# A change to a kernel

A Trainium2 kernel in raw Bass. Each change is traced through the code before it is run; then its result is given, and at the end why.

## The inputs

From the reference program:

~~~python
kernel_name = 'mk_conv_preact_d1_conv_nchw128_13a5b9'
~~~

The reference program's inputs, by name, type and shape:

~~~text
x: float32 [2, 128, 256, 256]
L0_conv_D: float32 [1, 128]
L0_conv_A_re0: float32 [128, 64]
L0_conv_A_im0: float32 [128, 64]
L0_conv_C_re0: float32 [2, 128, 64]
L0_conv_C_im0: float32 [2, 128, 64]
L0_conv_log_dt0: float32 [128]
L0_conv_A_re1: float32 [128, 64]
L0_conv_A_im1: float32 [128, 64]
L0_conv_C_re1: float32 [2, 128, 64]
L0_conv_C_im1: float32 [2, 128, 64]
L0_conv_log_dt1: float32 [128]
~~~

## The kernel

This version passes the check below. Parts that the changes do not touch are left out, as marked.

~~~python
import math
from contextlib import ExitStack
import concourse.bass as bass
from concourse import mybir
ALU = mybir.AluOpType
ACT = mybir.ActivationFunctionType
AX = mybir.AxisListType
F32 = mybir.dt.float32
F16 = mybir.dt.float16
I32 = mybir.dt.int32
P = 128
B, C, L = 2, 128, 256
N = 64
GC = 4
G = C // GC
UNITS = G * B
PAIRS = UNITS * 2
LOW, HIGH = 32, 8
ENT = LOW + HIGH
PART = 16
# ... lines 21 to 32 left out
Z_SCALE = 2.0 ** -15
# ... lines 34 to 37 left out
TWO_PI = 2.0 * math.pi
# ... lines 39 to 43 left out
SPLIT_LEAD = 3
# ... lines 45 to 49 left out
def conv_block(nc, x, D, params, coefs, out):
# ... lines 51 to 54 left out
    with ctx:
        def sb(name, shape, dt=F32, where=ctx):
            return where.enter_context(nc.sbuf_tensor(name, shape, dt))
        def pb(name, shape, where=ctx):
            return where.enter_context(nc.psum_tensor(name, shape, F32))
        def sem(name):
            return ctx.enter_context(nc.semaphore(name))
        x_sb = sb("x_sb", [P, 8, GC, 2 * L])
        W = sb("W", [P, 2, GC * 4, W_COLS], F16)
        d_bc = sb("d_bc", [P, C])
        y_bc = sb("y_bc", [P, C])
        ones = sb("ones", [P, P])
        eps_gn = sb("eps_gn", [P, 1])
        bst = sb("bst", [P, 2, 2, GC, 6])
        st = sb("st", [P, 2, 6])
        negm = sb("negm", [P, 2, 2])
        sq = sb("sq", [P, 2, 2])
# ... lines 72 to 76 left out
        t_coef = sb("t_coef", [P, 4, 2, 2, GC])
        turned = sb("turned", [P, 14, P])
        ident = sb("ident", [P, P])
# ... lines 80 to 83 left out
        ang = sb("ang", [P, 2, ENT * 2 * PART])
        osc = sb("osc", [P, 2, ENT * 2 * PART])
        g_a = sb("g_a", [P, 2, 2 * HIGH * 2 * PART])
        g_b = sb("g_b", [P, 2, 2 * HIGH * 2 * PART])
        krow = sb("krow", [P, 2 * HIGH, LOW])
        v16 = sb("v16", [P, 2, 2 * L], F16)
        l1 = sb("l1", [P, 1])
        rl1 = sb("rl1", [P, 1])
        l1_diag = sb("l1_diag", [P, P])
        y_half = sb("y_half", [P, PART])
        u_sb = sb("u_sb", [P, 4, 4, 2, P])
        xh = sb("xh", [P, 4, 4, 2, P], F16)
        xl = sb("xl", [P, 4, 4, 2, P], F16)
# ... lines 97 to 103 stand in the diff
        dt_pow = sb("dt_pow", [P, 2], where=gen)
        th = sb("th", [P, 2, 2 * N], where=gen)
        tau = sb("tau", [P, 2, 2 * N], where=gen)
        turns = sb("turns", [P, 2, 2 * N], where=gen)
        em = sb("em", [P, 2 * N], where=gen)
        ep = sb("ep", [P, 2 * N], where=gen)
        sin1 = sb("sin1", [P, 2 * N], where=gen)
# ... lines 111 to 131 stand in the diff
        gen_ps = pb("gen_ps", [P, 512])
        s_par = sem("modes_loaded")
        s_c = sem("coefficients_loaded")
        s_dbc = sem("d_broadcast")
        s_const = sem("constants_ready")
        s_dconst = sem("vector_constants_ready")
        s_v = sem("vector_chain")
        s_dt = sem("dt_ready")
        s_xz = sem("xz_ready")
        s_sqr = sem("squares_of_a_ready")
        s_tau = sem("tau_ready")
# ... lines 143 to 152 stand in the diff
        g_ang = sem("angles_ready")
        g_whole = sem("whole_turns_ready")
        g_frac = sem("fractions_ready")
        g_sine = sem("sines_ready")
        g_expo = sem("exponents_ready")
        g_mod = sem("moduli_ready")
        g_tab = sem("tables_ready")
        g_swap = sem("exchanged_in_psum")
        g_ga = sem("g_a_ready")
# ... lines 162 to 176 left out
        agg_done = sem("agg_done")
        stat_ps = sem("partition_sums_in_psum")
        negm_done = sem("negm_done")
        dev_done = sem("dev_done")
# ... lines 181 to 195 left out
        def x_pair(n):
            c = 2 * (n % 2)
            return x_sb[:, n // 2 % 8, c:c + 2, :]
# ... lines 199 to 201 left out
            return 2 * gg + 2 if gg < 2 else gg + 4
        def table(buf, c, i):
            return flat(buf, c, i).rearrange("p (e a h) -> p e a h", a=2, h=PART)
        def flat(buf, c, i):
            lo, hi = PIECES[i]
# ... lines 207 to 214 stand in the diff
            lo, hi = PIECES[i]
            rows = slice(2, 4) if i == 0 else slice(0, 2)
            return of_part(rows, c, hi - lo), per_entry(slice(0, HIGH) if i == 0 else slice(lo - HIGH, hi - HIGH))
        def exponent_operands(c, i):
            lo, hi = PIECES[i]
            return of_part(slice(4, 6), c, hi - lo), per_entry(
                slice(LOW, LOW + HIGH) if i == 0 else slice(lo - HIGH, hi - HIGH))
        def factor(c, kind, k):
            r = 6 + 4 * kind + 2 * k
            return of_part(slice(r, r + 2), c, HIGH)
        def g_of(buf, c):
            return buf[:, c % 2, :].rearrange("p (k e a h) -> p k e a h", k=2, e=HIGH, a=2)
        swapped = gen_ps[:, 0:HIGH * 2 * PART].rearrange("p (e a h) -> p e a h", e=HIGH, a=2)
        def timetable(j):
            for c in range(1, PARTS):
                at, r = (SECOND, j) if c == 1 else (LATER, j - THIRD_BEGINS - PART * (c - 2))
# ... lines 231 to 236 left out
        def _(sp):
            sp.dma_start(a_in[:, :], params).then_inc(s_par, 16)
            def load_x(U):
                sp.dma_start(x_sb[:, U % 8], x_v[U % 2, U // 2]).then_inc(x_loaded[U % 8], 16)
            def w_rows(g, first, last):
                return bass.AP(v_dram, (g * GC * 4 + first) * (2 * L),
                               [[2, P], [2 * L, last - first], [1, W_COLS]])
            def load_w(g):
                sp.dma_start(W[:, g % 2, :, :], w_rows(g, 0, GC * 4)).then_inc(w_loaded[g % 2], 16)
            def store_rows(c):
                sp.wait_ge(g_vhi, 2 * c + 2)
                sp.wait_ge(g_vlo, 2 * c + 2)
                for q in range(STRIPS):
                    ch = PART * c + PART // 2 * (q % 2)
                    sp.dma_start(v_dram.ap()[ch:ch + PART // 2, q // 2].rearrange("h l m -> h (l m)"),
                                 v16[32 * q:32 * q + PART // 2, :, :].rearrange("h l m -> h (l m)")).then_inc(g_vout, 16)
            sp.dma_start(c_in[:, :, :, :, :].rearrange("p i c a n -> p (i c a n)"), coefs).then_inc(s_c, 16)
# ... lines 254 to 267 left out
            for U in range(UNITS):
                if U + 8 < UNITS:
                    sp.wait_ge(u_done, 2 * U + 2)
                    sp.wait_ge(t_done, 2 * U + 2)
                    load_x(U + 8)
                if U:
                    sp.wait_ge(y_done, 4 * U)
                    sp.dma_start(out_v[(U - 1) % 2, (U - 1) // 2], t_sb[:, (U - 1) % 4, :, :]
                                 ).then_inc(stored[(U - 1) % 4], 16)
                if U == 6:
                    store_rows(1)
                if U % 8 == 6 and U > 6 and U // 8 + 1 < PARTS:
                    store_rows(U // 8 + 1)
                if U % 2 == 0 and U and U // 2 + 1 < G:
                    sp.wait_ge(s2_done, 4 * U)
                    if U % 8 == 6:
                        sp.wait_ge(g_vout, 16 * STRIPS * (U // 8 + 2))
                    load_w(U // 2 + 1)
            for c in (0, 2):
                sp.wait_ge(y_done, 2 * PAIRS - 2 + c)
# ... lines 288 to 291 left out
        def _(pool):
            pool.memset(ident[:, :], 0.0).then_inc(s_const, 1)
            pool.memset(ones[:, :], 1.0 / P).then_inc(s_const, 1)
# ... lines 295 to 297 left out
            pool.iota(steps[:, LOW:LOW + HIGH], pattern=[[LOW, HIGH]], base=0, channel_multiplier=0,
                      allow_small_or_imprecise_dtypes=True).then_inc(s_const, 1)
            pool.wait_ge(s_const, 5)
            pool.affine_select(out=ident[:, :], in_=ident[:, :], compare_op=ALU.not_equal, fill=1.0,
                               base=0, pattern=[[-1, P]], channel_multiplier=1).then_inc(s_const, 1)
# ... lines 303 to 328 stand in the diff
                m, r = negm[:, q, :], nw[:, q, 6:8]
                d = d_bc[:, GC * gg:GC * gg + GC].unsqueeze(1).to_broadcast([P, 2, GC])
                def wide(col):
                    return col.unsqueeze(2).to_broadcast([P, 2, GC])
                pool.wait_ge(rec_done, gg + 1)
# ... lines 334 to 337 left out
                pool.tensor_scalar(nw[:, q, 4:6], nw[:, q, 2:4], -0.5, 1.5, ALU.mult, ALU.add).then_inc(nw_done, 1)
# ... lines 339 to 343 left out
                pool.wait_ge(nw_done, gg * 6 + 6)
                pool.tensor_tensor(t_coef[:, gg % 4, 1, :, :], t_coef[:, gg % 4, 0, :, :], wide(m), ALU.mult
                                   ).then_inc(coef_done, 1)
                pool.wait_ge(coef_done, gg * 3 + 1)
                pool.tensor_scalar(t_coef[:, gg % 4, 0, :, :], t_coef[:, gg % 4, 0, :, :], 1.0, None, ALU.add
# ... lines 349 to 362 stand in the diff
                    ins = pool.tensor_scalar(t_sb[:, U % 4, c, :], x_sb[:, U % 8, c, :],
                                             t_coef[:, kk, 0, b, c:c + 1], t_coef[:, kk, 1, b, c:c + 1],
                                             ALU.mult, ALU.add)
                ins.then_inc(t_done, 1)
            def angles(c, i):
                pool.wait_ge(g_tab, 3 * c - 3)
                of, by = angle_operands(c, i)
                tt(table(ang, c, i), of, by, ALU.mult).then_inc(g_ang, 1)
            def exponents(c, i):
                pool.wait_ge(g_frac, 3 * c + i + 1)
                of, by = exponent_operands(c, i)
                tt(table(ang, c, i), of, by, ALU.mult).then_inc(g_expo, 1)
            def products(c, i):
                pool.wait_ge(g_mod, 3 * c + i + 1)
                pool.wait_ge(g_sine, 3 * c + i + 1)
                tt(flat(osc, c, i), flat(osc, c, i), flat(ang, c, i), ALU.mult).then_inc(g_tab, 1)
            def part_a(c, k):
                pool.wait_ge(g_tab, 3 * c + 1)
                pool.wait_ge(g_mode, c - 1)
                tt(g_of(g_a, c)[:, k], high(c), factor(c, 0, k), ALU.mult).then_inc(g_ga, 1)
            def part_sum(c, k):
                pool.wait_ge(g_gb, 2 * c + k + 1)
                pool.wait_ge(g_ga, 2 * c + k + 1)
                tt(g_of(g_a, c)[:, k], g_of(g_a, c)[:, k], g_of(g_b, c)[:, k], ALU.add).then_inc(g_sum, 1)
            def tables(j):
                for c, at, r in timetable(j):
# ... lines 389 to 391 left out
                        part_a(c, k)
                    for k in counted(at["sum"], r):
                        part_sum(c, k)
                    for i in counted(at["ang"], r):
                        angles(c, i)
# ... lines 397 to 424 stand in the diff
            act.activation(kw[:, 0, :], a_re, ACT.Square).then_inc(s_sqr, 1)
# ... lines 426 to 443 stand in the diff
                act.wait_ge(g_frac, 3 * c + i + 1)
                act.activation(flat(osc, c, i), flat(osc, c, i), ACT.Sin, bias=phase_2pi[:, 0:1],
                               scale=-TWO_PI).then_inc(g_sine, 1)
            def moduli(c, i):
                act.wait_ge(g_expo, 3 * c + i + 1)
                act.activation(flat(ang, c, i), flat(ang, c, i), ACT.Exp).then_inc(g_mod, 1)
            def root(gg):
                q = gg % 2
                ps = 8 * ((gg + 1) % 2)
                act.wait_ge(stat_ps, dev_count(gg))
                act.activation(ve[:, q, :], st_ps[:, ps + 4:ps + 6], ACT.Identity, bias=eps_gn[:, 0:1]
# ... lines 455 to 457 left out
            def deviation(gg):
                q = gg % 2
                means = st_ps[:, 8 * q:8 * q + 4].rearrange("p (u s) -> p u s", s=2)[:, :, 0]
                act.wait_ge(stat_ps, mean_count(gg))
                act.activation(negm[:, q, :], means, ACT.Copy, scale=-1.0).then_inc(negm_done, 1)
                act.wait_ge(negm_done, gg + 1)
                for u in range(2):
                    act.activation(sq[:, q, u:u + 1], st[:, q, 2 * u:2 * u + 1], ACT.Square,
                                   bias=negm[:, q, u:u + 1]).then_inc(dev_done, 1)
                act.wait_ge(dev_done, gg * 4 + 2)
                for u in range(2):
                    act.activation(st[:, 1 - q, 4 + u:5 + u], sq[:, q, u:u + 1], ACT.Identity,
                                   bias=st[:, q, 2 * u + 1:2 * u + 2]).then_inc(dev_done, 1)
            def split(n):
                if n >= PAIRS:
                    return
                kk, b = n // 4 % 4, n // 2 % 2
                act.wait_ge(coef_done, 3 * (n // 4) + 3)
                if n >= 4:
                    act.wait_ge(xl_done, n - 3)
                act.activation(u_sb[:, n % 4],
                               x_pair(n).rearrange("p c (s q t) -> p (c s) t q", s=2, t=2),
                               ACT.Identity, bias=u_coef[:, kk, 1, b:b + 1], scale=u_coef[:, kk, 0, b:b + 1]
                               ).then_inc(u_done, 1)
                act.wait_ge(u_done, n + 1)
                if n >= 4:
                    act.wait_ge(s1_done, n - 3)
                act.activation(xh[:, n % 4], u_sb[:, n % 4], ACT.Copy).then_inc(xh_done, 1)
            def z_hi(n):
                if n >= PAIRS:
# ... lines 488 to 491 left out
                act.activation(zh[:, n % 2], z_ps[:, n % 2].rearrange("p i (a r t) -> p (i a) t r", a=2, t=2)
                               [:, :, ::-1, ::-1], ACT.Copy, scale=Z_SCALE).then_inc(zh_done, 1)
            def tables(j):
                for c, at, r in timetable(j):
                    for i in counted(at["sine"], r):
# ... lines 497 to 535 stand in the diff
            deviation(1)
            for j in range(PAIRS):
                if j and j % 4 == 0 and j // 4 + 1 < G:
                    root(j // 4 + 1)
                split(j + SPLIT_LEAD)
# ... lines 541 to 543 left out
                if j == 2:
                    deviation(2)
                if j and j % 4 == 0 and j // 4 + 2 < G:
                    deviation(j // 4 + 2)
                tables(j)
        @block.tensor
# ... lines 550 to 560 stand in the diff
                pe.matmul(st_ps[:, 8 * q + 4:8 * q + 6], ones[:, :], st[:, q, 4:6], start=True, stop=True
# ... lines 562 to 568 stand in the diff
            def first_product(n):
                if n >= PAIRS:
                    return
                g = n // 4
# ... lines 573 to 581 left out
                for i in range(2):
                    row = 4 * (2 * (n % 2) + i)
                    for t in range(2):
                        n_mm = 0
                        for s in range(2):
                            for u, half in ((xh, 0), (xh, 1), (xl, 0)):
                                ins = pe.matmul(z_ps[:, n % 2, i, L * t:L * t + L], u[:, n % 4, 2 * i + s, t, :],
                                                W[:, g % 2, row + half, s:s + L], start=n_mm == 0, stop=n_mm == 5)
                                n_mm += 1
                ins.then_inc(s1_done, 1)
            def second_product(n):
# ... lines 593 to 596 left out
                for i in range(2):
                    row = 4 * (2 * (n % 2) + i) + 2
                    if n:
                        pe.wait_ge(y_done, 2 * n - 1 + i)
                    for s in range(2):
                        n_mm = 0
                        for t in range(2):
                            for z, half in ((zh, 0), (zh, 1), (zl, 0)):
                                ins = pe.matmul(y_ps[:, i, L * s:L * s + L], z[:, n % 2, 2 * i + t, s, :],
                                                W[:, w, row + half, t:t + L], start=n_mm == 0, stop=n_mm == 5)
                                n_mm += 1
# ... lines 608 to 614 stand in the diff
                pe.wait_ge(g_ybc, 2 * c)
                pe.matmul(gen_ps[:, 0:HIGH * 2 * PART], swap[:, :], flat(osc, c, 0), start=True, stop=True
                          ).then_inc(g_swap, 1)
            def mode_sums(c):
                half = PART // 2
                low = osc[:, c % 2, HIGH * 2 * PART:].rearrange("p (e a h) -> p e a h", a=2, h=PART)
                pe.wait_ge(g_tab, 3 * c + 3)
                pe.wait_ge(g_sum, 2 * c + 2)
                for h in range(half):
                    for q in range(STRIPS):
                        hh = half * (q % 2) + h
                        ins = pe.matmul(gen_ps[32 * q:32 * q + 32, 2 * HIGH * h:2 * HIGH * h + 2 * HIGH],
                                        low[:, :, q // 2, hh], g_of(g_a, c)[:, :, :, q // 2, hh], start=True, stop=True)
                ins.then_inc(g_mode, 1)
            def y_factor(c):
                pe.wait_ge(g_l1, 4 * c + 4)
                pe.matmul(gen_ps[:, 0:P], ones[:, :], l1_diag[:, :], start=True, stop=True).then_inc(g_yps, 1)
            def tables(j):
                for c, at, r in timetable(j):
                    if r == at["swap"]:
                        exchange(c)
                    if r == at["mode"]:
                        mode_sums(c)
# ... lines 638 to 668 stand in the diff
            for j in range(PAIRS):
                if j and j % 4 == 0 and j // 4 + 1 < G:
                    if j // 4 + 2 < G:
                        both_sums(j // 4 + 2)
                    else:
                        dev_sum(j // 4 + 1)
                first_product(j + 1)
                if j == 0:
                    dev_sum(1)
                tables(j)
                second_product(j)
                if j == 1:
                    mean_sum(2)
        @block.vector
        def _(dve):
            count = [0]
            def chain(ins):
                count[0] += 1
                ins.then_inc(s_v, 1)
                dve.wait_ge(s_v, count[0])
            def sums(n):
                if n >= PAIRS:
                    return
                U, q, u, c = n // 2, n // 4 % 2, n // 2 % 2, 2 * (n % 2)
                if c == 0:
                    dve.wait_ge(x_loaded[U % 8], 16 * (U // 8) + 16)
                for i in range(2):
                    dve.bn_stats(bst[:, q, u, c + i, :], x_sb[:, U % 8, c + i, :]).then_inc(bn_done, 1)
                if c == 2:
                    dve.wait_ge(bn_done, 2 * (n - 4) + 2)
                    dve.bn_aggr(st[:, q, 2 * u:2 * u + 2], bst[:, q, u].rearrange("p c s -> p (c s)")
                                ).then_inc(agg_done, 1)
            def root_reciprocal(gg):
                dve.wait_ge(sd_done, gg + 1)
                dve.reciprocal(r0[:, gg % 2, :], sd[:, gg % 2, :]).then_inc(rec_done, 1)
            def z_lo(n):
# ... lines 705 to 709 left out
                for s in range(2):
                    ins = dve.scalar_tensor_tensor(zl[:, k, :, s, :], z_v[:, :, 1 - s, ::-1], Z_SCALE,
                                                   zh[:, k, :, s, :], ALU.mult, ALU.subtract)
                ins.then_inc(zl_done, 1)
            def results(n):
                U, ch = n // 2, GC * (n // 4) + 2 * (n % 2)
                dve.wait_ge(t_done, n + 1)
                if n % PART == 0:
                    dve.wait_ge(g_ybc, 2 * (n // PART) + 2)
                for i in range(2):
# ... lines 720 to 722 left out
                    dve.scalar_tensor_tensor(t_v, y_v, y_bc[:, ch + i:ch + i + 1], t_v,
                                             ALU.mult, ALU.add).then_inc(y_done, 1)
            def whole_turns(c, i):
                dve.wait_ge(g_ang, 3 * c + i + 1)
                if c:
                    dve.wait_ge(g_mode, c - 1)
                dve.tensor_scalar(flat(osc, c, i), flat(ang, c, i), phase[:, 0:1], MAGIC, ALU.add, ALU.add
                                  ).then_inc(g_whole, 1)
            def fractions(c, i):
                dve.wait_ge(g_whole, 3 * c + i + 1)
                dve.scalar_tensor_tensor(flat(osc, c, i), flat(osc, c, i), MAGIC, flat(ang, c, i),
                                         ALU.subtract, ALU.subtract).then_inc(g_frac, 1)
# ... lines 735 to 737 left out
            def rows_out(c):
# ... lines 739 to 742 left out
                dve.tensor_reduce(l1[:, :], krow[:, :, :], AX.XY, ALU.add, apply_absolute_value=True).then_inc(g_l1, 1)
            forward = krow[:, 0:HIGH, :].rearrange("p m b -> p (m b)")[:, ::-1]
            backward = krow[:, HIGH:, :].rearrange("p m b -> p (m b)")
            def rows_high(c):
# ... lines 747 to 750 left out
                dve.reciprocal(rl1[:, :], l1[:, :]).then_inc(g_l1, 1)
# ... lines 752 to 756 left out
            def rows_low(c):
                for d, k in enumerate((forward, backward)):
                    dve.wait_ge(g_vhi, 2 * c + d + 1)
                    dve.scalar_tensor_tensor(v16[:, 1, L * d:L * d + L], k, rl1[:, 0:1], v16[:, 0, L * d:L * d + L],
                                             ALU.mult, ALU.subtract).then_inc(g_vlo, 1)
                dve.tensor_scalar(l1_diag[:, :], ident[:, :], l1[:, 0:1], None, ALU.mult
                                  ).then_inc(g_l1, 1)
            def y_scales(c):
                both_axes = gen_ps[:, 0:P].rearrange("p (a e h) -> p a e h", a=2, e=2)[:, :, :, 0:PART // 2]
                half = y_half[:, :].rearrange("p (e h) -> p e h", e=2)
# ... lines 767 to 788 left out
            w0, w1, w2 = (wk[:, i, :] for i in range(3))
            dve.memset(phase[0:N, :], 0.25).then_inc(s_dconst, 1)
            dve.memset(phase[N:P, :], 0.0).then_inc(s_dconst, 1)
            dve.memset(phase_2pi[0:N, :], 0.5 * math.pi).then_inc(s_dconst, 1)
            dve.memset(phase_2pi[N:P, :], 0.0).then_inc(s_dconst, 1)
            dve.memset(gen_ps[:, :], 0.0).then_inc(s_dconst, 1)
            def clamp(r, src):
                chain(dve.tensor_scalar(r, src, -87.0, 88.0, ALU.max, ALU.min))
            def exponent(k, r):
                chain(dve.tensor_scalar(k, r, 1.0 / math.log(2.0), MAGIC, ALU.mult, ALU.add))
                chain(dve.tensor_scalar(k, k, MAGIC, None, ALU.subtract))
            def remainder(k, r, part):
                chain(dve.scalar_tensor_tensor(r, k, -part, r, ALU.mult, ALU.add))
            def two_to(power, k):
                chain(dve.tensor_scalar(power.bitcast(I32), k, 127.0, float(2 ** 23), ALU.add, ALU.mult))
            def horner(res, r, f):
                if f == 5040.0:
                    ins = dve.tensor_scalar(res, r, 1.0 / f, None, ALU.mult)
                else:
                    ins = dve.scalar_tensor_tensor(res, res, 1.0 / f, r, ALU.add, ALU.mult)
                count[0] += 1
                ins.then_inc(s_v, 1)
            def horner_ready():
                dve.wait_ge(s_v, count[0])
            dve.wait_ge(s_par, 16)
            dk, dr = wk[:, 0, 0:2], wk[:, 1, 0:2]
            clamp(dr, ldt)
            exponent(dk, dr)
            remainder(dk, dr, LN2_HI)
            remainder(dk, dr, LN2_LO)
            two_to(dt_pow[:, :], dk)
            for f in (5040.0, 720.0, 120.0, 24.0, 6.0, 2.0, 1.0):
                horner(dt[:, :], dr, f)
                horner_ready()
            dve.scalar_tensor_tensor(dt[:, :], dt[:, :], 1.0, dt_pow[:, :], ALU.add, ALU.mult).then_inc(s_dt, 1)
            dve.wait_ge(s_dt, 1)
            for a in range(2):
                cols = slice(a * N, a * N + N)
                dve.tensor_scalar(th[:, 0, cols], a_im[:, cols], dt[:, a:a + 1], None, ALU.mult)
                ins = dve.tensor_scalar(th[:, 1, cols], a_im[:, cols], dt[:, a:a + 1], float(LOW), ALU.mult, ALU.mult)
            chain(ins)
            chain(dve.tensor_scalar(turns[:, :, :], th[:, :, :], 1.0 / TWO_PI, MAGIC, ALU.mult, ALU.add))
            chain(dve.tensor_scalar(turns[:, :, :], turns[:, :, :], MAGIC, None, ALU.subtract))
            chain(dve.scalar_tensor_tensor(tau[:, :, :], turns[:, :, :], -TP1, th[:, :, :], ALU.mult, ALU.add))
# ... lines 833 to 840 stand in the diff
            def exponents(i):
# ... lines 842 to 911 stand in the diff
                dve.wait_ge(g_gb, k + 1)
                dve.tensor_tensor(g_of(g_a, 0)[:, k], g_of(g_a, 0)[:, k], g_of(g_b, 0)[:, k], ALU.add).then_inc(g_sum, 1)
            rows_out(0)
            root_reciprocal(0)
# ... lines 916 to 920 left out
            for i in range(3):
                whole_turns(1, i)
            for i in range(3):
                fractions(1, i)
# ... lines 925 to 927 left out
            for j in range(PAIRS):
# ... lines 929 to 961 left out
~~~

## The check

Each version is built for the chip and then run in the instruction-level simulator with its race detector on. The run must end, and the outputs must be finite and agree with the reference within bounds. A version can fail by a data race, a semaphore race, a deadlock, NaN or inf, wrong values, a read of memory that it has not written, or a refusal by the build. The simulator fills memory that was never written with NaN and refuses most reads of bytes that still belong to an earlier tile.

## Change 1, to the kernel above

~~~diff
--- before.py
+++ after.py
@@ -97,7 +97,7 @@
         zh = sb("zh", [P, 2, 4, 2, P], F16)
         zl = sb("zl", [P, 2, 4, 2, P], F16)
         gen = ExitStack()
-        srcs = sb("srcs", [P, 14, N], where=gen)
+        srcs = sb("srcs", [P, 14, 2, N], where=gen)
         a_in = sb("a_in", [P, 4 * N + 2], where=gen)
         c_in = sb("c_in", [P, 2, 2, 2, N], where=gen)
         dt = sb("dt", [P, 2], where=gen)
@@ -111,21 +111,21 @@
         sinh = sb("sinh", [P, 2 * N], where=gen)
         sinh2 = sb("sinh2", [P, 2 * N], where=gen)
         wk = sb("wk", [P, 3, 2 * N], where=gen)
-        kw = sb("kw", [P, 6, 2 * N], where=gen)
-        kc = sb("kc", [P, 6, 2, 2 * N], where=gen)
+        kw = sb("kw", [P, 12, 2 * N], where=gen)
+        kc = sb("kc", [P, 4, 2, 2 * N], where=gen)
+        xz = sb("xz", [P, 2 * N], where=gen)
         gen.close()
         t_sb = sb("t_sb", [P, 4, GC, 2 * L])
         a_re = a_in[:, 0:2 * N]
         a_im = a_in[:, 2 * N:4 * N]
         ldt = a_in[:, 4 * N:4 * N + 2]
-        xz = srcs[:, 4:6, :].rearrange("p a n -> p (a n)")
         genp = ExitStack()
-        p_turn = pb("p_turn", [N, 2, 512], where=genp)
-        p_kturn = pb("p_kturn", [N, 2, 512], where=genp)
+        p_turn = pb("p_turn", [P, 2, 512], where=genp)
+        p_kturn = pb("p_kturn", [P, 2, 512], where=genp)
         genp.close()
         z_ps = pb("z_ps", [P, 2, 2, 512])
         genq = ExitStack()
-        p_first = pb("p_first", [N, 14, PART], where=genq)
+        p_first = pb("p_first", [P, 2, 512], where=genq)
         genq.close()
         y_ps = pb("y_ps", [P, 2, 512])
         st_ps = pb("st_ps", [P, 512])
@@ -143,10 +143,11 @@
         s_k = sem("pool_mode_chain")
         s_sin = sem("mode_sines_ready")
         s_ksrc = sem("k_sources_ready")
+        s_kdup = sem("k_sources_doubled")
         s_turn = sem("turned_in_psum")
         s_turned = sem("turned_in_sbuf")
         s_first = sem("first_turned_in_psum")
-        s_firsted = sem("first_turned_in_sbuf")
+        s_firsted = sem("first_k_imaginary_in_sbuf")
         s_kturn = sem("k_turned_in_psum")
         s_kturned = sem("k_turned_in_sbuf")
         s_as = sem("scalar_statistics_chain")
@@ -207,8 +208,12 @@
             return buf[:, c % 2, lo * 2 * PART:hi * 2 * PART]
         def high(c):
             return table(osc, c, 0)
+        def first_rows(rows):
+            bank, r = (0, rows.start) if rows.start < 6 else (1, rows.start - 6)
+            return p_first[:, bank, PART * r:PART * r + 2 * PART].rearrange("p (a h) -> p a h", a=2)
         def of_part(rows, c, e):
-            return turned[:, rows, PART * c:PART * c + PART].unsqueeze(1).to_broadcast([P, e, 2, PART])
+            of = turned[:, rows, PART * c:PART * c + PART] if c or rows.start >= 10 else first_rows(rows)
+            return of.unsqueeze(1).to_broadcast([P, e, 2, PART])
         def per_entry(cols):
             return steps[:, cols].unsqueeze(2).unsqueeze(3).to_broadcast([P, cols.stop - cols.start, 2, PART])
         def angle_operands(c, i):
@@ -303,26 +308,10 @@
             pool.wait_ge(s_const, 6)
             pool.tensor_copy(swap[:, 0:N], ident[:, N:P]).then_inc(s_const, 1)
             pool.tensor_copy(swap[:, N:P], ident[:, 0:N]).then_inc(s_const, 1)
-            count = [0]
-            def after(*instructions):
-                for ins in instructions:
-                    ins.then_inc(s_k, 1)
-                count[0] += len(instructions)
-                pool.wait_ge(s_k, count[0])
             def tt(out, a, b, op):
                 return pool.tensor_tensor(out, a, b, op)
-            k = [kw[:, i, :] for i in range(6)]
-            c_re = c_in[:, 0].rearrange("p c a n -> p c (a n)")
-            c_im = c_in[:, 1].rearrange("p c a n -> p c (a n)")
-            def both(row):
-                return row.unsqueeze(1).to_broadcast([P, 2, 2 * N])
             pool.wait_ge(s_sqr, 2)
-            after(tt(k[2], k[0], k[1], ALU.add))
-            pool.wait_ge(s_tau, 1)
-            pool.wait_ge(s_c, 16)
-            after(tt(kc[:, 0], c_re, both(a_re), ALU.mult), tt(kc[:, 1], c_im, both(a_im), ALU.mult),
-                  tt(kc[:, 2], c_re, both(a_im), ALU.mult), tt(kc[:, 3], c_im, both(a_re), ALU.mult))
-            after(tt(kc[:, 4], kc[:, 0], kc[:, 1], ALU.add), tt(kc[:, 5], kc[:, 2], kc[:, 3], ALU.subtract))
+            pool.tensor_tensor(kw[:, 2, :], kw[:, 0, :], kw[:, 1, :], ALU.add).then_inc(s_k, 1)
             pool.wait_ge(s_dbc, 16)
             def newton(gg):
                 q = gg % 2
@@ -349,14 +338,17 @@
                                    ).then_inc(coef_done, 1)
                 pool.tensor_scalar(u_coef[:, gg % 4, :, :], nw[:, q, 6:10].rearrange("p (c u) -> p c u", c=2),
                                    U_SCALE, None, ALU.mult).then_inc(coef_done, 1)
-            def split(n):
+            def low(n):
                 if n >= PAIRS:
                     return
-                U, kk, b = n // 2, n // 4 % 4, n // 2 % 2
                 pool.wait_ge(xh_done, n + 1)
                 if n >= 4:
                     pool.wait_ge(s1_done, n - 3)
                 pool.tensor_tensor(xl[:, n % 4], u_sb[:, n % 4], xh[:, n % 4], ALU.subtract).then_inc(xl_done, 1)
+            def residual(n):
+                if n >= PAIRS:
+                    return
+                U, kk, b = n // 2, n // 4 % 4, n // 2 % 2
                 if U >= 4:
                     pool.wait_ge(stored[U % 4], 16 * (U // 4))
                 for c in (2 * (n % 2), 2 * (n % 2) + 1):
@@ -397,28 +389,34 @@
                     for i in counted(at["expo"], r):
                         exponents(c, i)
             newton(0)
-            pool.wait_ge(s_turned, 4)
+            pool.wait_ge(s_turned, 2)
             for i in range(3):
                 angles(1, i)
+            low(0)
+            low(1)
             pool.wait_ge(s_kturn, 1)
-            for n in range(3):
-                split(n)
+            residual(0)
+            low(2)
+            residual(1)
+            residual(2)
             newton(1)
             for j in range(PAIRS):
                 if j and j % 4 == 0 and j // 4 + 1 < G:
                     newton(j // 4 + 1)
-                split(j + SPLIT_LEAD)
+                low(j + SPLIT_LEAD)
+                residual(j + SPLIT_LEAD)
                 tables(j)
         @block.scalar
         def _(act):
             junk = u_sb[:, 0:2].rearrange("p k c t q -> p (k c t q)")
             def unit_mean(U):
                 act.wait_ge(x_loaded[U], 16)
-                act.wait_ge(s_as, 2 * U)
-                act.activation(junk, x_sb[:, U].rearrange("p c w -> p (c w)"), ACT.Copy, scale=-1.0 / (GC * 2 * L),
-                               accum_out=negm[:, 0, U:U + 1]).then_inc(s_as, 1)
+                if U:
+                    act.wait_ge(s_as, U)
+                act.activation(junk, x_sb[:, U].rearrange("p c w -> p (c w)"), ACT.Copy, scale=1.0 / (GC * 2 * L),
+                               accum_out=st[:, 0, 2 * U:2 * U + 1]).then_inc(s_as, 1)
             def unit_squares(U):
-                act.wait_ge(s_as, 2 * U + 1)
+                act.wait_ge(s_as, U + 2)
                 act.activation(junk, x_sb[:, U].rearrange("p c w -> p (c w)"), ACT.Square,
                                bias=negm[:, 0, U:U + 1], accum_out=sq[:, 0, U:U + 1]).then_inc(s_as, 1)
             act.wait_ge(s_par, 16)
@@ -426,18 +424,17 @@
             act.activation(kw[:, 1, :], a_im, ACT.Square).then_inc(s_sqr, 1)
             act.wait_ge(s_dt, 1)
             for a in range(2):
-                act.activation(srcs[:, 4 + a, :], a_re[:, a * N:a * N + N], ACT.Copy, scale=dt[:, a:a + 1]
+                act.activation(xz[:, a * N:a * N + N], a_re[:, a * N:a * N + N], ACT.Copy, scale=dt[:, a:a + 1]
                                ).then_inc(s_xz, 1)
+            for half in range(2):
+                for a in range(2):
+                    act.activation(srcs[:, 4 + a, half, :], a_re[:, a * N:a * N + N], ACT.Copy, scale=dt[:, a:a + 1]
+                                   ).then_inc(s_xz, 1)
             unit_mean(0)
-            act.wait_ge(s_first, 1)
-            for half in range(2):
-                act.activation(turned[N * half:N * half + N, 0:6, 0:PART], p_first[:, 0:6, :], ACT.Copy
-                               ).then_inc(s_firsted, 1)
+            unit_mean(1)
             act.wait_ge(s_tau, 1)
-            act.activation(sin1[:, :], srcs[:, 0:2, :].rearrange("p a n -> p (a n)"), ACT.Sin, scale=TWO_PI
-                           ).then_inc(s_sin, 1)
-            act.activation(sinh[:, :], srcs[:, 0:2, :].rearrange("p a n -> p (a n)"), ACT.Sin, scale=math.pi
-                           ).then_inc(s_sin, 1)
+            act.activation(sin1[:, :].rearrange("p (a n) -> p a n", a=2), srcs[:, 0:2, 0, :], ACT.Sin, scale=TWO_PI).then_inc(s_sin, 1)
+            act.activation(sinh[:, :].rearrange("p (a n) -> p a n", a=2), srcs[:, 0:2, 0, :], ACT.Sin, scale=math.pi).then_inc(s_sin, 1)
             act.wait_ge(s_sin, 2)
             act.activation(sinh2[:, :], sinh[:, :], ACT.Square).then_inc(s_sin, 1)
             def sines(c, i):
@@ -497,39 +494,40 @@
                         sines(c, i)
                     for i in counted(at["mod"], r):
                         moduli(c, i)
-            def turned_rows(rows, cols, src, done):
-                for half in range(2):
-                    act.activation(turned[N * half:N * half + N, rows, cols], src, ACT.Copy,
-                                   scale=-1.0 if half and rows.start == 6 else 1.0).then_inc(done, 1)
+            def turned_rows(first, last, src, done):
+                act.activation(turned[:, first:last, PART:P], src[:, 0:(last - first) * P].rearrange(
+                    "p (r h) -> p r h", h=P)[:, :, PART:P], ACT.Copy).then_inc(done, 1)
+            def doubled(kind):
+                act.wait_ge(s_ksrc, kind + 1)
+                rows = slice(6 + 4 * kind, 10 + 4 * kind)
+                act.activation(srcs[:, rows, 1, :], srcs[:, rows, 0, :], ACT.Copy, scale=1.0 if kind else -1.0
+                               ).then_inc(s_kdup, 1)
+            act.wait_ge(stat_ps, 1)
+            act.activation(negm[:, 0, :], st_ps[:, 0:4].rearrange("p (u s) -> p u s", s=2)[:, :, 0], ACT.Copy,
+                           scale=-1.0).then_inc(negm_done, 1)
+            act.wait_ge(negm_done, 1)
+            unit_squares(0)
             act.wait_ge(s_dconst, 4)
             for i in range(3):
                 sines(0, i)
-            unit_squares(0)
             for i in range(3):
                 moduli(0, i)
-            unit_mean(1)
             unit_squares(1)
             act.wait_ge(s_as, 4)
-            act.activation(st[:, 0, 0:4].rearrange("p (u s) -> p u s", s=2)[:, :, 0], negm[:, 0, :], ACT.Copy,
-                           scale=-1.0).then_inc(agg_done, 1)
-            act.activation(st[:, 0, 0:4].rearrange("p (u s) -> p u s", s=2)[:, :, 1], sq[:, 0, :], ACT.Copy,
-                           scale=1.0 / (GC * 2 * L)).then_inc(agg_done, 1)
+            act.activation(st[:, 1, 4:6], sq[:, 0, :], ACT.Copy, scale=1.0 / (GC * 2 * L)).then_inc(dev_done, 4)
+            for kind in range(2):
+                doubled(kind)
             act.wait_ge(s_first, 2)
-            for kind in range(2):
-                rows = slice(6 + 4 * kind, 10 + 4 * kind)
-                turned_rows(rows, slice(0, PART), p_first[:, rows, :], s_firsted)
-            deviation(0)
+            act.activation(turned[:, 10:14, 0:PART], p_first[:, 1, 4 * PART:8 * PART].rearrange("p (r h) -> p r h", h=PART),
+                           ACT.Copy).then_inc(s_firsted, 1)
             root(0)
             act.wait_ge(s_turn, 1)
-            turned_rows(slice(0, 4), slice(PART, P), p_turn[:, 0, :].rearrange("p (r h) -> p r h", h=P)[:, :, PART:P],
-                        s_turned)
-            turned_rows(slice(4, 6), slice(PART, P), p_turn[:, 1, 0:256].rearrange("p (r h) -> p r h", h=P)[:, :, PART:P],
-                        s_turned)
-            split(0)
+            turned_rows(0, 4, p_turn[:, 0], s_turned)
+            turned_rows(4, 6, p_turn[:, 1], s_turned)
             act.wait_ge(s_kturn, 1)
             for kind in range(2):
-                turned_rows(slice(6 + 4 * kind, 10 + 4 * kind), slice(PART, P),
-                            p_kturn[:, kind, :].rearrange("p (r h) -> p r h", h=P)[:, :, PART:P], s_kturned)
+                turned_rows(6 + 4 * kind, 10 + 4 * kind, p_kturn[:, kind], s_kturned)
+            split(0)
             split(1)
             z_hi(0)
             split(2)
@@ -550,11 +548,14 @@
         def _(pe):
             def mean_sum(gg):
                 q = gg % 2
-                pe.wait_ge(agg_done, gg * 2 + 2)
                 if gg:
+                    pe.wait_ge(agg_done, gg * 2)
                     pe.wait_ge(ve_done, gg)
-                pe.matmul(st_ps[:, 8 * q:8 * q + 4], ones[:, :], st[:, q, 0:4], start=True, stop=True
-                          ).then_inc(stat_ps, 1)
+                else:
+                    pe.wait_ge(s_as, 2)
+                out, src = (t.rearrange("p (u s) -> p u s", s=2)[:, :, 0:2 if gg else 1]
+                            for t in (st_ps[:, 8 * q:8 * q + 4], st[:, q, 0:4]))
+                pe.matmul(out, ones[:, :], src, start=True, stop=True).then_inc(stat_ps, 1)
             def dev_sum(gg):
                 q = (gg + 1) % 2
                 pe.wait_ge(dev_done, gg * 4 + 4)
@@ -562,7 +563,7 @@
                           ).then_inc(stat_ps, 1)
             def both_sums(gg):
                 q = gg % 2
-                pe.wait_ge(agg_done, gg * 2 + 2)
+                pe.wait_ge(agg_done, gg * 2)
                 pe.wait_ge(dev_done, gg * 4)
                 pe.matmul(st_ps[:, 8 * q:8 * q + 6], ones[:, :], st[:, q, :], start=True, stop=True
                           ).then_inc(stat_ps, 1)
@@ -608,7 +609,7 @@
                     ins.then_inc(s2_done, 1)
             def keep_clock_up(n):
                 for _ in range(n):
-                    pe.matmul(y_ps[:, 1, :], ident[:, :], turned[:, 0:4, :].rearrange("p r h -> p (r h)"),
+                    pe.matmul(y_ps[:, 1, 0:2 * P], ident[:, :], turned[:, 0:2, :].rearrange("p r h -> p (r h)"),
                               start=True, stop=True)
             def exchange(c):
                 pe.wait_ge(g_tab, 3 * c + 1)
@@ -638,31 +639,36 @@
                     if r == at["y"]:
                         y_factor(c)
             def turn_first(r):
-                return pe.transpose(p_first[:, r, :], srcs[0:PART, r, :], ident[0:PART, 0:PART])
+                bank, k = (0, r) if r < 6 else (1, r - 6)
+                return pe.transpose(p_first[:, bank, PART * k:PART * k + PART],
+                                    srcs[0:PART, r].rearrange("p d n -> p (d n)"), ident[0:PART, 0:PART])
             def turn(dst, r):
-                return pe.transpose(dst, srcs[:, r, :], ident[:, :])
+                return pe.transpose(dst, srcs[:, r].rearrange("p d n -> p (d n)"), ident[:, :])
             pe.wait_ge(s_const, 8)
-            pe.wait_ge(s_xz, 2)
             pe.wait_ge(s_tau, 1)
-            for r in range(6):
+            for r in range(4):
+                turn_first(r)
+            pe.wait_ge(s_xz, 6)
+            for r in range(4, 6):
                 ins = turn_first(r)
             ins.then_inc(s_first, 1)
             for r in range(6):
                 ins = turn(p_turn[:, r // 4, 128 * (r % 4):128 * (r % 4) + 128], r)
             ins.then_inc(s_turn, 1)
+            mean_sum(0)
+            exchange(0)
+            dev_sum(0)
             pe.wait_ge(s_ksrc, 2)
+            pe.wait_ge(s_kdup, 2)
             for r in range(6, 14):
                 ins = turn_first(r)
             ins.then_inc(s_first, 1)
-            exchange(0)
-            mean_sum(0)
-            dev_sum(0)
             mode_sums(0)
             for r in range(8):
                 ins = turn(p_kturn[:, r // 4, 128 * (r % 4):128 * (r % 4) + 128], 6 + r)
             ins.then_inc(s_kturn, 1)
             y_factor(0)
-            pe.wait_ge(s_turned, 4)
+            pe.wait_ge(s_turned, 2)
             keep_clock_up(3)
             first_product(0)
             mean_sum(1)
@@ -833,8 +839,8 @@
             chain(dve.scalar_tensor_tensor(tau[:, :, :], turns[:, :, :], -TP2, tau[:, :, :], ALU.mult, ALU.add))
             chain(dve.scalar_tensor_tensor(tau[:, :, :], turns[:, :, :], -TP3, tau[:, :, :], ALU.mult, ALU.add))
             chain(dve.tensor_scalar(tau[:, :, :], tau[:, :, :], 1.0 / TWO_PI, -0.5, ALU.mult, ALU.max))
-            dve.tensor_scalar(srcs[:, 0:4, :].rearrange("p r n -> p (r n)"), tau[:, :, :].rearrange("p l n -> p (l n)"),
-                              0.5, None, ALU.min).then_inc(s_tau, 1)
+            halves = tau[:, :, :].rearrange("p l (a n) -> p (l a) n", a=2).unsqueeze(2).to_broadcast([P, 4, 2, N])
+            dve.tensor_scalar(srcs[:, 0:4], halves, 0.5, None, ALU.min).then_inc(s_tau, 1)
             def angles(i):
                 of, by = angle_operands(0, i)
                 dve.tensor_tensor(table(ang, 0, i), of, by, ALU.mult).then_inc(g_ang, 1)
@@ -842,70 +848,79 @@
                 of, by = exponent_operands(0, i)
                 dve.wait_ge(g_frac, i + 1)
                 dve.tensor_tensor(table(ang, 0, i), of, by, ALU.mult).then_inc(g_expo, 1)
-            rden = kw[:, 2, :]
-            dve.wait_ge(s_xz, 2)
-            clamp(w1, xz)
-            exponent(w0, w1)
-            dve.wait_ge(s_firsted, 2)
+            rden = kw[:, 3, :]
+            b_re, b_im, e_re, e_im = (kw[:, i, :] for i in range(4, 8))
+            f_re, f_im, p0, p1 = (kw[:, i, :] for i in range(8, 12))
+            dve.wait_ge(s_k, 1)
+            chain(dve.reciprocal(rden, kw[:, 2, :]))
+            dve.wait_ge(s_first, 1)
             dve.wait_ge(s_const, 5)
             dve.wait_ge(s_dconst, 2)
             angles(0)
             angles(1)
+            angles(2)
+            whole_turns(0, 0)
+            dve.wait_ge(s_xz, 2)
+            clamp(w1, xz[:, :])
+            whole_turns(0, 1)
+            fractions(0, 0)
+            exponent(w0, w1)
+            whole_turns(0, 2)
+            fractions(0, 1)
             remainder(w0, w1, LN2_HI)
-            whole_turns(0, 0)
-            angles(2)
+            fractions(0, 2)
             remainder(w0, w1, LN2_LO)
-            fractions(0, 0)
-            whole_turns(0, 1)
+            exponents(0)
             horner(em[:, :], w1, 5040.0)
-            whole_turns(0, 2)
+            dve.scalar_tensor_tensor(b_re, a_re, 2.0, rden, ALU.mult, ALU.mult)
             horner_ready()
             horner(em[:, :], w1, 720.0)
-            fractions(0, 1)
+            exponents(1)
             horner_ready()
             horner(em[:, :], w1, 120.0)
-            fractions(0, 2)
-            horner_ready()
+            chain(dve.scalar_tensor_tensor(b_im, a_im, 2.0, rden, ALU.mult, ALU.mult))
             horner(em[:, :], w1, 24.0)
-            exponents(0)
+            exponents(2)
             horner_ready()
             horner(em[:, :], w1, 6.0)
-            exponents(1)
             horner_ready()
             horner(em[:, :], w1, 2.0)
-            exponents(2)
+            two_to(w2, w0)
+            horner(em[:, :], w1, 1.0)
             horner_ready()
-            horner(em[:, :], w1, 1.0)
-            two_to(w2, w0)
             chain(dve.tensor_tensor(em[:, :], em[:, :], w2, ALU.mult))
-            dve.wait_ge(s_k, 1)
-            dve.reciprocal(rden, rden)
             dve.tensor_tensor(ep[:, :], em[:, :], w2, ALU.add)
             chain(dve.scalar_tensor_tensor(em[:, :], w2, -1.0, em[:, :], ALU.add, ALU.add))
-            k4, k5 = kw[:, 4, :], kw[:, 5, :]
             def both(row):
                 return row.unsqueeze(1).to_broadcast([P, 2, 2 * N])
             dve.wait_ge(s_sin, 3)
-            dve.scalar_tensor_tensor(k4, sinh2[:, :], -2.0, ep[:, :], ALU.mult, ALU.mult)
-            chain(dve.tensor_tensor(k5, ep[:, :], sin1[:, :], ALU.mult))
-            dve.tensor_tensor(k4, k4, em[:, :], ALU.add)
-            chain(dve.scalar_tensor_tensor(k5, k5, 2.0, rden, ALU.mult, ALU.mult))
-            dve.wait_ge(s_k, 7)
-            chain(dve.scalar_tensor_tensor(k4, k4, 2.0, rden, ALU.mult, ALU.mult))
-            dve.tensor_tensor(kc[:, 1], kc[:, 5], both(k5), ALU.mult)
-            dve.tensor_tensor(kc[:, 3], kc[:, 4], both(k5), ALU.mult)
-            dve.tensor_tensor(kc[:, 0], kc[:, 4], both(k4), ALU.mult)
-            chain(dve.tensor_tensor(kc[:, 2], kc[:, 5], both(k4), ALU.mult))
+            dve.scalar_tensor_tensor(e_re, sinh2[:, :], -2.0, ep[:, :], ALU.mult, ALU.mult)
+            chain(dve.tensor_tensor(e_im, ep[:, :], sin1[:, :], ALU.mult))
+            dve.tensor_tensor(p1, e_im, b_im, ALU.mult)
+            chain(dve.tensor_tensor(e_re, e_re, em[:, :], ALU.add))
+            dve.tensor_tensor(p0, e_re, b_re, ALU.mult)
+            dve.tensor_tensor(f_im, e_im, b_re, ALU.mult)
+            chain(dve.tensor_tensor(w0, e_re, b_im, ALU.mult))
+            dve.tensor_tensor(f_re, p0, p1, ALU.add)
+            chain(dve.tensor_tensor(f_im, f_im, w0, ALU.subtract))
+            dve.wait_ge(s_c, 16)
+            c_re = c_in[:, 0].rearrange("p c a n -> p c (a n)")
+            c_im = c_in[:, 1].rearrange("p c a n -> p c (a n)")
+            dve.tensor_tensor(kc[:, 0], c_re, both(f_re), ALU.mult)
+            chain(dve.tensor_tensor(kc[:, 1], c_im, both(f_im), ALU.mult))
+            dve.tensor_tensor(kc[:, 2], c_re, both(f_im), ALU.mult)
             part = [kc[:, i].rearrange("p c (a n) -> p (c a) n", a=2) for i in range(4)]
-            dve.tensor_tensor(srcs[:, 6:10, :], part[0], part[1], ALU.add).then_inc(s_ksrc, 1)
-            dve.tensor_tensor(srcs[:, 10:14, :], part[2], part[3], ALU.subtract).then_inc(s_ksrc, 1)
+            dve.tensor_tensor(srcs[:, 6:10, 0, :], part[0], part[1], ALU.subtract).then_inc(s_ksrc, 1)
+            chain(dve.tensor_tensor(kc[:, 3], c_im, both(f_re), ALU.mult))
+            dve.tensor_tensor(srcs[:, 10:14, 0, :], part[2], part[3], ALU.add).then_inc(s_ksrc, 1)
             for i in range(3):
                 dve.wait_ge(g_mod, i + 1)
                 dve.tensor_tensor(flat(osc, 0, i), flat(osc, 0, i), flat(ang, 0, i), ALU.mult).then_inc(g_tab, 1)
-            dve.wait_ge(s_firsted, 6)
+            dve.wait_ge(s_first, 2)
             dve.wait_ge(g_tab, 1)
             for k in range(2):
                 dve.tensor_tensor(g_of(g_a, 0)[:, k], high(0), factor(0, 0, k), ALU.mult).then_inc(g_ga, 1)
+            dve.wait_ge(s_firsted, 1)
             part_b(0, 0)
             part_b(0, 1)
             for k in range(2):
~~~

### Trace

1. Hunks in order.
- `srcs` gains a doubled axis. `kw` grows to 12 rows, `kc` shrinks to 4, and `xz` becomes its own buffer. `p_turn` and `p_kturn` go to 128 partitions, and `p_first` becomes `[P, 2, 512]`, two banks.
- `s_kdup` is added. `of_part` takes part-0 rows below 10 from PSUM through `first_rows`.
- Pool loses the `kc` products, and its `split` becomes `low` and `residual`.
- ACT: `unit_mean` writes `st`, `xz` is written separately, `srcs` rows 4:6 are doubled, and `deviation(0)` is replaced by `negm` from `st_ps`. `turned_rows` increments once per call, and only rows 10:14 of part 0 are copied into `turned`.
- PE: `mean_sum(0)` waits on `s_as`, the `agg_done` counts drop by 2, `keep_clock_up` reads `turned[:, 0:2, :]`, and transposes are reordered.
- DVE: `srcs[:, 0:4]` is written doubled, the `e`, `b`, `f` algebra is new, and the waits change to `s_first` 2 and `s_firsted` 1.

2. SBUF. The `gen` group in bytes: `srcs` 7168, `a_in` 1032, `c_in` 2048, `dt` and `dt_pow` 16, `th`/`tau`/`turns` 3072, `em`, `ep` and three sine rows 2560, `wk` 1536, `kw` 6144, `kc` 4096, `xz` 512. The sum is 28184. `t_sb`, allocated after `gen.close()`, takes 32768 and still covers it, so the peak does not grow. `residual(0)` writes over `srcs` after `pool.wait_ge(s_kturn, 1)`. PE increments that after reading `srcs`, behind `s_ksrc` 2 and `s_kdup` 2, which follow the last uses of `kw`, `kc` and `c_in`. Closed.

3. PSUM. `p_turn` and `p_kturn` take four banks under `z_ps`, and `p_first` takes two under `y_ps`. With `st_ps` and `gen_ps` the total is eight. Rows 0:6 sit in bank 0 of `p_first`, rows 6:14 in bank 1 (8 × 16 × 4 = 512 bytes). PE writing rows 6:14 while DVE reads rows 4:6 touches different banks. Closed.

4. Statistics. Could `s_as` be miscounted? `unit_mean(0)` gives 1, `unit_mean(1)` waits 1 and gives 2, PE waits 2, `unit_squares(0)` waits 2 and gives 3, `unit_squares(1)` waits 3 and gives 4. `stat_ps` becomes 1 from the mean, then `negm` is read. `dev_done` jumps to 4, which `dev_sum(0)` awaits, and `deviation(1)` awaits 6, its own next two. `mean_sum(1)` waits `agg_done` 2, given by the DVE `bn_aggr` pair for n = 5 and 7. The bias is now the full mean, so the squares already hold the between-partition term. `exchange(0)` needs `g_tab` 1, and that DVE product needs ACT sines and moduli, which stand behind `negm_done` and so behind the preceding `mean_sum(0)`. No cycle is seen. The count of `s_kturned`, now 2 instead of 4, decides nothing here.

5. DVE chain. `horner(..., 120.0)` is followed by `chain(... b_im ...)`, whose wait includes the horner increment. `two_to` chains after the 2.0 step in the same way. `p0`, `f_im` and `w0` precede `f_re` and `f_im`, with the chain on the last. `kc[:, 2]` is followed by the chained `kc[:, 3]` before `part[2]` is read. Each `tensor_tensor` that reads `p_first` has one PSUM input, the `steps` or `osc` side being SBUF. Closed.

6. Algebra. Real row, new: `c_re*f_re - c_im*f_im`. With f_re = e_re·b_re + e_im·b_im and f_im = e_im·b_re − e_re·b_im this equals the old sum. Imaginary row, old: `kc[5]*k4 - kc[4]*k5` with kc5 = c_re·a_im − c_im·a_re, which is minus the imaginary part of C·conj(a)·E (times 2/|a|²). New: `part[2], part[3], ALU.add` = c_re·f_im + c_im·f_re, which is plus that part. Does a scale restore the sign? `doubled` uses `1.0 if kind else -1.0`, so rows 10:14 keep +, just as the old `turned_rows` applied −1 only to rows 6:10. The copy to `turned[:, 10:14, 0:PART]` has no scale. `part_sum` still adds, and the sine is positive. The row is negated: a value fault, visible only if the run reaches its comparison.

7. Bank 1 of `p_first` after `s_first` 2. ACT reads it: `act.wait_ge(s_first, 2)` then the copy of `p_first[:, 1, 4 * PART:8 * PART]`. DVE reads it: `dve.wait_ge(s_first, 2)` then `factor(0, 0, k)`, rows 6:10. `dve.wait_ge(s_firsted, 1)` stands only after these. Nothing orders the two reads. The Trainium skill's PSUM page says that ScalarE and VectorE reads of one bank and quadrant collide even on disjoint columns. On the chip this is a fault. Whether a detector that looks for a write in the pair reports two reads is not settled by the code.

8. Who writes `turned` for rows 0:2? The old code filled columns 0:16 by `turned[N * half:..., 0:6, 0:PART]`, and that block is removed. The new writes are `turned_rows(0, 4, ...)` and `turned_rows(4, 6, ...)`, both restricted to `PART:P`, the k rows 6:14 in `PART:P`, and rows 10:14 in `0:PART`. Columns 0:16 of rows 0:10 get no writer. `of_part` avoids them, since c = 0 with rows below 10 goes to `first_rows`.
`keep_clock_up` does not avoid them: `turned[:, 0:2, :].rearrange("p r h -> p (r h)")` covers columns 0:16 and 128:144 of the 256 streamed. It runs as `keep_clock_up(3)` after `pe.wait_ge(s_turned, 2)`, which orders only `PART:P`. Could a left-out memset fill them? On pool, `s_const` reaches 5 with `ident`, `ones`, the `steps` iota and two unseen increments, and `eps_gn` and the low `steps` also need a writer. Those lines also stand in the old code, where the removed copy was the natural writer. No printed line writes these bytes.

9. What follows from that read. `turned` is a buffer of its own, so its bytes hold the NaN fill. Identity times NaN would put NaN into `y_ps[:, 1, 0:16]` and `[128:144]`, were the read let through. `second_product` later overwrites with `start=n_mm == 0`, so the NaN would not reach `out`, but the read itself has happened. It happens on every schedule, since PE reaches it unconditionally.

10. Weighing. The certain and earliest clearly checked fault is PE reading `turned[:, 0:2, 0:16]`, which no printed instruction writes. The two-engine read of bank 1 comes earlier in time but involves no write. The negated imaginary row would show only at the end. Forecast: the run is stopped at the keep-clock matmul for reading memory never written, with the bank conflict as the main alternative.

Verdict before the run: it reads memory that it has not written, or goes out of bounds (chance of passing: 5 in 100).

### Result

The version failed with a data race.

~~~text
PsumBankConflict: PSUM bank conflict (core 0): DVE READ(p_first) and the earlier Activation READ(p_first) both use PSUM bank 5, partitions 0-31, and nothing orders them: the earlier instruction is Activation instruction #26 and engine DVE is only synchronized with Activation instructions through #25.
Prior Instruction I-2055 : ACT Activation wait:S[first_turned_in_psum]>=2 out=[dt.float32@turned_set+1280:[[1792, 128], [128, 4], [1, 16]]] in=[dt.float32@p_first_set+576:[[1024, 128], [1, 64]], 0, 1, 0] func=ActivationFunctionType.Copy  update:S[first_k_imaginary_in_sbuf]++1
Current Instruction I-11075 : DVE TensorTensor wait:S[tables_ready]>=1 out=[dt.float32@g_a_set:[[1024, 128], [1, 256]]] in=[dt.float32@osc_set:[[2560, 128], [1, 256]], dt.float32@p_first_set+512:[[1024, 128], [0, 8], [1, 32]]] op=AluOpType.mult  update:S[g_a_ready]++1
~~~

## Trying a fix

Step 7 found this: ACT reads `p_first_set+576`, DVE `+512`, both in bank 5; DVE is synchronized through Activation #25, while the copy is #26. DVE must wait for `s_firsted` before its products. Steps 8 and 6 name two later faults, the unwritten keep-clock columns and the sign; both need mending.

~~~diff
--- before.py
+++ after.py
@@ -610,5 +610,5 @@
             def keep_clock_up(n):
                 for _ in range(n):
-                    pe.matmul(y_ps[:, 1, 0:2 * P], ident[:, :], turned[:, 0:2, :].rearrange("p r h -> p (r h)"),
+                    pe.matmul(y_ps[:, 1, 0:2 * (P - PART)], ident[:, :], turned[:, 0:2, PART:P],
                               start=True, stop=True)
             def exchange(c):
@@ -903,5 +903,5 @@
             chain(dve.tensor_tensor(w0, e_re, b_im, ALU.mult))
             dve.tensor_tensor(f_re, p0, p1, ALU.add)
-            chain(dve.tensor_tensor(f_im, f_im, w0, ALU.subtract))
+            chain(dve.tensor_tensor(f_im, w0, f_im, ALU.subtract))
             dve.wait_ge(s_c, 16)
             c_re = c_in[:, 0].rearrange("p c a n -> p c (a n)")
@@ -911,15 +911,15 @@
             dve.tensor_tensor(kc[:, 2], c_re, both(f_im), ALU.mult)
             part = [kc[:, i].rearrange("p c (a n) -> p (c a) n", a=2) for i in range(4)]
-            dve.tensor_tensor(srcs[:, 6:10, 0, :], part[0], part[1], ALU.subtract).then_inc(s_ksrc, 1)
+            dve.tensor_tensor(srcs[:, 6:10, 0, :], part[0], part[1], ALU.add).then_inc(s_ksrc, 1)
             chain(dve.tensor_tensor(kc[:, 3], c_im, both(f_re), ALU.mult))
-            dve.tensor_tensor(srcs[:, 10:14, 0, :], part[2], part[3], ALU.add).then_inc(s_ksrc, 1)
+            dve.tensor_tensor(srcs[:, 10:14, 0, :], part[2], part[3], ALU.subtract).then_inc(s_ksrc, 1)
             for i in range(3):
                 dve.wait_ge(g_mod, i + 1)
                 dve.tensor_tensor(flat(osc, 0, i), flat(osc, 0, i), flat(ang, 0, i), ALU.mult).then_inc(g_tab, 1)
             dve.wait_ge(s_first, 2)
+            dve.wait_ge(s_firsted, 1)
             dve.wait_ge(g_tab, 1)
             for k in range(2):
                 dve.tensor_tensor(g_of(g_a, 0)[:, k], high(0), factor(0, 0, k), ALU.mult).then_inc(g_ga, 1)
-            dve.wait_ge(s_firsted, 1)
             part_b(0, 0)
             part_b(0, 1)
~~~

The moved wait puts the ACT copy before both DVE reads; that copy needs only earlier DVE results, so no cycle arises. Keep-clock now streams 224 columns that `s_turned` covers, with a split source pattern. Negating `f_im` keeps the real rows and restores the old imaginary sign. The remaining risk lies in left-out lines, such as an unseen wait on `s_kturned` for 4, or in another bank conflict that was hidden. Chance of passing: 80 in 100.

The patched version passed the check.

The run confirms the moved wait, which cures the conflict; nothing was run on a chip. It gives up the overlap of DVE's two products with ACT's copy. Placing rows 10:14 in bank 0, which has room, should allow it without the conflict. The sign and keep-clock edits were not run alone. "that copy needs only earlier DVE results" is false: it waits for PE's `s_first` 2, which also needs ACT's `s_kdup`. No unseen wait deadlocked.

## Why change 1 failed

The Trainium skill's PSUM page gives the deciding rule: accesses by two engines to one bank and quadrant collide, ScalarE read with VectorE read and disjoint columns included. Before the change only ACT read `p_first`; for these products DVE read `turned`, behind `dve.wait_ge(s_firsted, 6)`. A chip would be harmed whenever the two reads overlap, with `PSUM_COLLISION` and mostly wrong data.

The trace in hindsight. Step 10 went wrong. Step 7 found the exact pair and the rule, and left open whether a detector reports two reads. The run shows that it reports two unordered reads of one bank. Step 10 therefore ranked the pair below the keep-clock read.

The order was also fixed by the code. `keep_clock_up(3)` follows `mode_sums(0)`, which waits for `g_sum` 2. On DVE those sums come after the products that read `p_first` and after `dve.wait_ge(s_firsted, 1)`, so the conflict had to be met first.

Step 8's read of `turned[:, 0:2, 0:PART]` has no printed writer, and the patched version reads `PART:P` instead; its failure was not run. Step 6's negated imaginary rows recount correctly; the patched version reverses `f_im` and uses add for rows 6:10 and subtract for rows 10:14. That value error was not run either. The byte sum of 28184 in step 2 holds.

To carry over. When a change lets a second engine read a PSUM tile directly, check every pair of accesses by two different engines (TensorE, ScalarE, VectorE) per bank and quadrant, reads against reads included, for waits that order them. Then follow the semaphores to see which fault the run must meet first.
